# A change to a kernel

A Trainium2 kernel in Tile. Each change is traced through the code before it is run; then its result is given, and at the end why.

## The reference

~~~python
import numpy as np
import jax
import jax.numpy as jnp
def _softmax(x, axis=-1):
    return jax.nn.softmax(x, axis=axis)
def _gelu(x):
    return jax.nn.gelu(x, approximate=True)
def _silu(x):
    return jax.nn.silu(x)
def _sigmoid(x):
    return jax.nn.sigmoid(x)
def _layernorm(x, axis=-1, eps=1e-05):
    m = jnp.mean(x, axis=axis, keepdims=True)
    v = jnp.var(x, axis=axis, keepdims=True)
    return (x - m) / jnp.sqrt(v + eps)
def _scatter_add(tgt, idx, src, axis=0):
    return tgt.at[idx].add(src)
def _segment_sum(src, seg, n):
    return jax.ops.segment_sum(src, seg, n)
kernel_name = 'mk_seq_preln_d1_jaxref_r8_f1b352'
def setup_inputs(seed: int=0):
    np.random.seed(seed)
    _w = jnp.asarray
    def _L0_attn_setup():
        import jax, jax.numpy as jnp
        import numpy as np
        import math
        S = 128
        EPS = 1e-05
        def _rope_seq(x):
            B, L, two, s = x.shape
            half = s // 2
            pos = jnp.arange(L, dtype=jnp.float32)[:, None]
            inv_freq = 10000.0 ** (jnp.arange(half, dtype=jnp.float32) / half)
            sinusoid = pos[..., None] * inv_freq[None, None, :]
            sin = jnp.sin(sinusoid)
            cos = jnp.cos(sinusoid)
            x1, x2 = jnp.split(x, 2, axis=-1)
            return jnp.concatenate([x1 * cos - x2 * sin, x2 * cos + x1 * sin], axis=-1)
        key = jax.random.key(seed)
        ks = jax.random.split(key, 8)
        B, L, D = (8, 128, 128)
        E = 2 * D
        x = jax.random.normal(ks[0], (B, L, D), dtype=jnp.float32)
        g = jnp.ones((1,), dtype=jnp.float32)
        uv_w = jax.random.normal(ks[1], (2 * E + S, D), dtype=jnp.float32) * 0.02
        gamma = jax.random.uniform(ks[2], (2, S), dtype=jnp.float32)
        beta = jax.random.uniform(ks[3], (2, S), dtype=jnp.float32)
        w_rel = jax.random.uniform(ks[4], (2 * L - 1,), dtype=jnp.float32)
        o_w = jax.random.normal(ks[5], (D, E), dtype=jnp.float32) * 0.02
        res_scale = jnp.ones((D,), dtype=jnp.float32)
        return {'x': x, 'g': g, 'uv_w': uv_w, 'gamma': gamma, 'beta': beta, 'w_rel': w_rel, 'o_w': o_w, 'res_scale': res_scale}
    _L0_attn_in = _L0_attn_setup()
    def _L0_ffn_setup():
        import jax, jax.numpy as jnp
        import numpy as np
        B, S, H, F, E, K = (4, 512, 128, 512, 8, 2)
        LN_EPS = 1e-05
        key = jax.random.key(seed)
        kx, kr, k1, k2 = jax.random.split(key, 4)
        x = jax.random.normal(kx, (B, S, H), dtype=jnp.float32)
        gamma = jnp.ones((H,), jnp.float32)
        beta = jnp.zeros((H,), jnp.float32)
        Wr = jax.random.normal(kr, (H, E), jnp.float32) * 0.02
        br = jnp.zeros((E,), jnp.float32)
        W1 = jax.random.normal(k1, (E, H, F), jnp.float32) * (1.0 / np.sqrt(H))
        b1 = jnp.zeros((E, F), jnp.float32)
        W2 = jax.random.normal(k2, (E, F, H), jnp.float32) * (1.0 / np.sqrt(F))
        b2 = jnp.zeros((E, H), jnp.float32)
        return {'x': x, 'gamma': gamma, 'beta': beta, 'Wr': Wr, 'br': br, 'W1': W1, 'b1': b1, 'W2': W2, 'b2': b2}
    _L0_ffn_in = _L0_ffn_setup()
    _d = {'L0_attn_x': _L0_attn_in['x'], 'L0_attn_g': _L0_attn_in['g'], 'L0_attn_uv_w': _L0_attn_in['uv_w'], 'L0_attn_gamma': _L0_attn_in['gamma'], 'L0_attn_beta': _L0_attn_in['beta'], 'L0_attn_w_rel': _L0_attn_in['w_rel'], 'L0_attn_o_w': _L0_attn_in['o_w'], 'L0_attn_res_scale': _L0_attn_in['res_scale'], 'L0_ffn_gamma': _L0_ffn_in['gamma'], 'L0_ffn_beta': _L0_ffn_in['beta'], 'L0_ffn_Wr': _L0_ffn_in['Wr'], 'L0_ffn_br': _L0_ffn_in['br'], 'L0_ffn_W1': _L0_ffn_in['W1'], 'L0_ffn_b1': _L0_ffn_in['b1'], 'L0_ffn_W2': _L0_ffn_in['W2'], 'L0_ffn_b2': _L0_ffn_in['b2']}
    _x0 = _d['L0_attn_x']
    _d['L0_attn_x'] = jax.random.normal(jax.random.fold_in(jax.random.key(seed), 1), (8, 512, 128), dtype=_x0.dtype)
    del _x0
    return _d
def reference(L0_attn_x, L0_attn_g, L0_attn_uv_w, L0_attn_gamma, L0_attn_beta, L0_attn_w_rel, L0_attn_o_w, L0_attn_res_scale, L0_ffn_gamma, L0_ffn_beta, L0_ffn_Wr, L0_ffn_br, L0_ffn_W1, L0_ffn_b1, L0_ffn_W2, L0_ffn_b2):
    def _L0_attn_ref(x, g, uv_w, gamma, beta, w_rel, o_w, res_scale):
        import jax, jax.numpy as jnp
        import numpy as np
        import math
        S = 128
        EPS = 1e-05
        def _rope_seq(x):
            B, L, two, s = x.shape
            half = s // 2
            pos = jnp.arange(L, dtype=jnp.float32)[:, None]
            inv_freq = 10000.0 ** (jnp.arange(half, dtype=jnp.float32) / half)
            sinusoid = pos[..., None] * inv_freq[None, None, :]
            sin = jnp.sin(sinusoid)
            cos = jnp.cos(sinusoid)
            x1, x2 = jnp.split(x, 2, axis=-1)
            return jnp.concatenate([x1 * cos - x2 * sin, x2 * cos + x1 * sin], axis=-1)
        B, L, D = x.shape
        E = (uv_w.shape[0] - S) // 2
        sqrt_s = math.sqrt(S)
        norm = jnp.linalg.norm(x, axis=-1, keepdims=True) * D ** (-0.5)
        xn = x / jnp.maximum(norm, EPS) * g
        uv = jax.nn.silu(xn @ uv_w.T)
        u = uv[..., :E]
        v = uv[..., E:2 * E]
        base = uv[..., 2 * E:]
        base = base[:, :, None, :] * gamma[None, None] + beta
        base = _rope_seq(base)
        q = base[:, :, 0]
        k = base[:, :, 1]
        qk = jnp.einsum('bis,bjs->bij', q, k)
        idx = jnp.arange(L)[None, :] - jnp.arange(L)[:, None] + (L - 1)
        qk = qk + w_rel[idx][None]
        kernel = jnp.square(jax.nn.relu(qk / sqrt_s))
        out = u * jnp.einsum('bij,bje->bie', kernel, v)
        out = out @ o_w.T
        return x * res_scale + out
    def _L0_ffn_ref(x, gamma, beta, Wr, br, W1, b1, W2, b2):
        import jax, jax.numpy as jnp
        import numpy as np
        B, S, H, F, E, K = (4, 512, 128, 512, 8, 2)
        LN_EPS = 1e-05
        residual = x
        mu = jnp.mean(x, axis=-1, keepdims=True)
        var = jnp.var(x, axis=-1, keepdims=True)
        xn = (x - mu) * jax.lax.rsqrt(var + LN_EPS) * gamma + beta
        probs = jax.nn.softmax(xn @ Wr + br, axis=-1)
        scores, idx = jax.lax.top_k(probs, K)
        def expert_fn(w):
            W1_e, b1_e, W2_e, b2_e = w
            return jax.nn.relu(xn @ W1_e + b1_e) @ W2_e + b2_e
        full = jax.lax.map(expert_fn, (W1, b1, W2, b2))
        full = jnp.moveaxis(full, 0, 2)
        c = jnp.einsum('ef,efh->eh', jax.nn.relu(b1), W2) + b2
        c_total = c.sum(axis=0)
        sel_full = jnp.take_along_axis(full, idx[..., None], axis=2)
        c_sel = c[idx]
        output = jnp.sum(scores[..., None] * (sel_full - c_sel + c_total), axis=2)
        return residual + output
    x = L0_attn_x
    x = x + _L0_attn_ref(_layernorm(x, axis=-1), L0_attn_g, L0_attn_uv_w, L0_attn_gamma, L0_attn_beta, L0_attn_w_rel, L0_attn_o_w, L0_attn_res_scale)
    x = x + _L0_ffn_ref(_layernorm(x, axis=-1), L0_ffn_gamma, L0_ffn_beta, L0_ffn_Wr, L0_ffn_br, L0_ffn_W1, L0_ffn_b1, L0_ffn_W2, L0_ffn_b2)
    return x
_drawn_inputs = setup_inputs
def setup_inputs(seed=0):
    import zlib
    import numpy as np
    out = dict(_drawn_inputs(seed))
    spreads = {'L0_attn_res_scale': (1.0, 0.2),
     'L0_ffn_gamma': (1.0, 0.2),
     'L0_ffn_beta': (0.0, 0.1),
     'L0_ffn_br': (0.0, 0.1),
     'L0_ffn_b1': (0.0, 0.1),
     'L0_ffn_b2': (0.0, 0.1)}
    factors = {}
    for name, (base, spread) in spreads.items():
        noise = np.random.default_rng([zlib.crc32(name.encode()), seed]).standard_normal(out[name].shape)
        drawn = base * np.exp(spread * noise) if base else spread * noise
        out[name] = jnp.asarray(drawn.astype(out[name].dtype))
    for name, factor in factors.items():
        out[name] = (out[name] * factor).astype(out[name].dtype)
    return out
~~~

## The kernel

This version passes the check below. Lines that stand in the diff are not repeated here, as marked.

~~~python
# ... lines 1 to 5 stand in the diff
from concourse import mybir
# ... lines 7 to 17 stand in the diff
    tc: tile.TileContext,
    x: bass.AP,
    g: bass.AP,
    uvT: bass.AP,
    gbcols: bass.AP,
    rel: bass.AP,
    owT: bass.AP,
    res_scale: bass.AP,
# ... lines 26 to 58 stand in the diff
        return t
    xs = {0: load_x(0)}
    uv_sb = const.tile([D, uvT.shape[1]], F32, name="uv_sb")
    nc.sync.dma_start(uv_sb, uvT)
    gb_sb = const.tile([P, 8], F32, name="gb_sb")
    nc.sync.dma_start(gb_sb, gbcols)
    g_sb = const.tile([P, 1], F32, name="g_sb")
    nc.sync.dma_start(g_sb, g.to_broadcast([P, 1]))
    cos_sb = const.tile([P, L], F32, name="cos_sb")
    nc.sync.dma_start(cos_sb, cosT)
    sin_sb = const.tile([P, L], F32, name="sin_sb")
    nc.sync.dma_start(sin_sb, sinT)
    rs_sb = const.tile([P, D], F32, name="rs_sb")
    nc.sync.dma_start(rs_sb, res_scale.to_broadcast([P, D]))
    bias_sb = const.tile([P, BW], F32, name="bias_sb")
    nc.sync.dma_start(bias_sb, rel)
    ow_sb = const.tile([P, NEC, D], F32, name="ow_sb")
    nc.sync.dma_start(ow_sb, owT.rearrange("(c p) d -> p c d", p=P))
    fgb_sb = const.tile([P, 2], F32, name="fgb_sb")
    nc.sync.dma_start(fgb_sb, fgb)
    wr_sb = const.tile([D, NE], F32, name="wr_sb")
# ... lines 80 to 104 stand in the diff
        gs = const.tile([P, L], F32, name=f"gs_{j}")
        gb = const.tile([P, L], F32, name=f"gb_{j}")
        tb = work.tile([P, L], F32, tag="rope_t", name=f"rope_tb_{j}")
        nc.vector.tensor_scalar(gc, cos_sb, gb_sb[:, j : j + 1], None, ALU.mult)
        nc.vector.tensor_scalar(gs, sin_sb, gb_sb[:, 2 + j : 3 + j], None, ALU.mult)
        nc.vector.tensor_scalar(tb, cos_sb, gb_sb[:, 4 + j : 5 + j], None, ALU.mult)
        nc.vector.scalar_tensor_tensor(
# ... lines 112 to 166 stand in the diff
                pp, uv_sb[:, col : col + P], xnT, start=True, stop=True
            )
            nc.scalar.activation(dst, pp, AF.Silu)
        bT = work.tile([P, L], F32, tag="bT", name=f"bT_{b}")
# ... lines 171 to 177 stand in the diff
                at = (2 * h + c) * P
                nc.tensor.matmul(
                    pv[:, c, :],
                    xnT[:, at : at + P],
                    uv_sb[:, E : 2 * E],
                    start=True,
# ... lines 184 to 190 stand in the diff
        for j, eng in ((0, nc.vector), (1, nc.gpsimd)):
            gc, gs, gb = rope[j]
            t = work.tile([P, L], F32, tag="rope_t", name=f"rope_t_{b}_{j}")
            r = work.tile([P, L], F32, tag=f"rope_{j}", name=f"rope_{b}_{j}")
            eng.tensor_tensor(r, bT, gc, ALU.mult)
            eng.tensor_tensor(t, bsT, gs, ALU.mult)
            eng.tensor_tensor(r, r, t, ALU.add)
# ... lines 198 to 216 stand in the diff
                nc.tensor.matmul(
                    pav,
                    v[:, jt, c * P : (c + 1) * P],
                    kern[:, jt, :],
                    start=(jt == 0),
                    stop=(jt == NT - 1),
                )
            nc.vector.scalar_tensor_tensor(
                ua[:, c, :], pav, 1.0 / P, u[:, c, :], ALU.mult, ALU.mult
            )
        po = ps.tile([P, NT, D], F32, tag="ps", name=f"pout_{b}")
        for it in range(NT):
            for c in range(NEC):
                nc.tensor.matmul(
                    po[:, it, :],
                    ua[:, c, it * P : (it + 1) * P],
                    ow_sb[:, c, :],
                    start=(c == 0),
                    stop=(c == NEC - 1),
                )
# ... lines 237 to 252 stand in the diff
            nc.tensor.matmul(
                pl[:, c, :], xT[:, c * P : (c + 1) * P], wr_sb, start=True, stop=True
# ... lines 255 to 367 stand in the diff
    angle = np.arange(L, dtype=np.float32)[None, :] * inv_freq[:, None]
    cos = np.cos(angle.astype(np.float64)).astype(np.float32)
    sin = np.sin(angle.astype(np.float64)).astype(np.float32)
    return np.concatenate([cos, cos]), np.concatenate([-sin, sin])
def kernel(
    L0_attn_x,
    L0_attn_g,
    L0_attn_uv_w,
    L0_attn_gamma,
    L0_attn_beta,
    L0_attn_w_rel,
    L0_attn_o_w,
    L0_attn_res_scale,
    L0_ffn_gamma,
    L0_ffn_beta,
    L0_ffn_Wr,
    L0_ffn_br,
    L0_ffn_W1,
    L0_ffn_b1,
    L0_ffn_W2,
    L0_ffn_b2,
):
    import concourse.bacc as bacc
    from concourse.bass_utils import run_bass_kernel_spmd
    B, L, D = L0_attn_x.shape
    S = L0_attn_gamma.shape[1]
    E = (L0_attn_uv_w.shape[0] - S) // 2
    NE, F = L0_ffn_b1.shape
    swap = np.r_[S // 2 : S, 0 : S // 2]
    uvT = np.asarray(L0_attn_uv_w).T
    gamma, beta = np.asarray(L0_attn_gamma).T, np.asarray(L0_attn_beta).T
# ... lines 399 to 404 stand in the diff
        "uvT": np.concatenate([uvT, uvT[:, 2 * E :][:, swap]], 1),
        "gbcols": np.concatenate([gamma, gamma[swap], beta, beta[swap]], 1),
        "rel": np.asarray(L0_attn_w_rel)[at],
        "owT": np.asarray(L0_attn_o_w).T,
        "res_scale": np.reshape(L0_attn_res_scale, (1, D)),
# ... lines 410 to 421 stand in the diff
    args = [
# ... lines 423 to 430 stand in the diff
~~~

## The check

Each version is built for the chip and then run in the instruction-level simulator with its race detector on. The run must end, and the outputs must be finite and agree with the reference within bounds. A version can fail by a data race, a semaphore race, a deadlock, NaN or inf, wrong values, a read of memory that it has not written, or a refusal by the build. The simulator fills memory that was never written with NaN and refuses most reads of bytes that still belong to an earlier tile. Tile gives a tile its slot at its first write; tiles of one tag take their slots in the order in which the code first writes them, while other ready work may be reordered; a deadlock over slots is found when the kernel is built.

## Change 1, to the kernel above

~~~diff
--- before.py
+++ after.py
@@ -1,5 +1,5 @@
 import math
-from contextlib import ExitStack
+from contextlib import ExitStack, nullcontext
 import numpy as np
 import concourse.bass as bass
 import concourse.tile as tile
@@ -7,11 +7,30 @@
 from concourse._compat import with_exitstack
 from concourse.masks import make_identity
 F32 = mybir.dt.float32
+BF16 = mybir.dt.bfloat16
+I32 = mybir.dt.int32
 AF = mybir.ActivationFunctionType
 ALU = mybir.AluOpType
 AX = mybir.AxisListType
 PSUM = bass.MemoryType.PSUM
 P = 128
+T = 256
+def _consts(B, L, NE):
+    n = B * L
+    p = np.arange(P)[:, None]
+    slots = p * (T // P) + np.arange(T // P)[None, :]
+    tiles = 2 * n // T + NE - 1
+    rows = {
+        "tri": (p < np.arange(P)[None, :]),
+        "tok": np.arange(n // P)[None, :] * P + p,
+        "region": np.arange(NE)[None, :] * (n + T) + 0 * p,
+        "expert": np.arange(NE)[None, :] + 0 * p,
+        "desc": NE - np.arange(NE)[None, :] + 0 * p,
+        "slot": slots,
+        "spare": n + slots,
+        "step": np.arange(tiles)[None, :] + 0 * p,
+    }
+    return {k: v.astype(np.float32) for k, v in rows.items()}
 @with_exitstack
 def preln_attn_moe_kernel(
     ctx: ExitStack,
@@ -26,33 +45,39 @@
     fgb: bass.AP,
     wr: bass.AP,
     br: bass.AP,
-    w1: bass.AP,
+    we: bass.AP,
     b1T: bass.AP,
-    w2: bass.AP,
-    b2T: bass.AP,
+    b2: bass.AP,
     cosT: bass.AP,
     sinT: bass.AP,
+    cst: bass.AP,
     out: bass.AP,
+    consts,
 ):
     nc = tc.nc
     B, L, D = x.shape
     E = owT.shape[0]
-    NE, _, F = w1.shape
+    NE = wr.shape[1]
+    NFC = b1T.shape[2]
+    F = NFC * P
     NT = L // P
     NEC = E // P
-    NFC = F // P
     BW = 2 * L - P
     EPS = 1e-5
+    N = B * L
+    J = T // P
+    NSTEPS = 2 * N // T + NE - 1
+    PAY = D + 2
     const = ctx.enter_context(tc.tile_pool(name="const", bufs=1))
     io = ctx.enter_context(tc.tile_pool(name="io", bufs=3))
     work = ctx.enter_context(tc.tile_pool(name="work", bufs=2))
     small = ctx.enter_context(tc.tile_pool(name="small", bufs=3))
     dram = ctx.enter_context(
-        tc.tile_pool(name="dram", bufs=2, space=bass.MemoryType.DRAM)
+        tc.tile_pool(name="dram", bufs=1, space=bass.MemoryType.DRAM)
     )
     ps = ctx.enter_context(tc.tile_pool(name="ps", bufs=3, space=PSUM))
     ps_h = ctx.enter_context(tc.tile_pool(name="ps_h", bufs=3, space=PSUM))
-    ps_o = ctx.enter_context(tc.tile_pool(name="ps_o", bufs=2, space=PSUM))
+    ps_f = ctx.enter_context(tc.tile_pool(name="ps_f", bufs=2, space=PSUM))
     def load_x(b):
         t = io.tile([P, NT, D], F32, tag="x", name=f"x_{b}")
         nc.sync.dma_start(t, x[b].rearrange("(c p) d -> p c d", p=P))
@@ -80,25 +105,40 @@
     nc.sync.dma_start(wr_sb, wr)
     br_sb = const.tile([P, NE], F32, name="br_sb")
     nc.sync.dma_start(br_sb, br.to_broadcast([P, NE]))
+    cst_sb = const.tile([P, cst.shape[1]], F32, name="cst_sb")
+    nc.sync.dma_start(cst_sb, cst)
     b1_sb = const.tile([P, NE, NFC], F32, name="b1_sb")
     nc.sync.dma_start(b1_sb, b1T)
-    b2_sb = const.tile([P, NE], F32, name="b2_sb")
-    nc.sync.dma_start(b2_sb, b2T)
-    w1_sb, w2_sb = [], []
+    b2_sb = const.tile([NE, D], F32, name="b2_sb")
+    nc.sync.dma_start(b2_sb, b2)
+    w2_sb = []
     for e in range(NE):
-        t1 = const.tile([D, F], F32, name=f"w1_{e}")
-        nc.sync.dma_start(t1, w1[e])
-        t2 = const.tile([P, NFC, D], F32, name=f"w2_{e}")
-        nc.sync.dma_start(t2, w2[e].rearrange("(c p) d -> p c d", p=P))
-        w1_sb.append(t1)
-        w2_sb.append(t2)
+        t = const.tile([P, F], F32, name=f"w2_{e}")
+        nc.sync.dma_start(t, we[e][:, F : 2 * F])
+        w2_sb.append(t)
+    def cc(name):
+        at, n = consts[name]
+        return cst_sb[:, at : at + n]
     ident = const.tile([P, P], F32, name="ident")
     make_identity(nc, ident)
-    eps_sb = const.tile([P, 1], F32, name="eps_sb")
-    nc.vector.memset(eps_sb, EPS)
-    desc = const.tile([P, NE], F32, name="desc")
-    for e in range(NE):
-        nc.vector.memset(desc[:, e : e + 1], float(NE - e))
+    ones = const.tile([P, P], F32, name="ones")
+    nc.vector.memset(ones, 1.0)
+    tri_bf = const.tile([P, P], BF16, name="tri_bf")
+    nc.vector.tensor_copy(tri_bf, cc("tri"))
+    ones_bf = const.tile([P, P], BF16, name="ones_bf")
+    nc.vector.memset(ones_bf, 1.0)
+    half = const.tile([P, 2, NT], F32, name="half")
+    nc.vector.memset(half[:, 0, :], -0.5)
+    nc.vector.memset(half[:, 1, :], 0.5)
+    mhalf = const.tile([P, 2, NT], F32, name="mhalf")
+    nc.vector.memset(mhalf, -0.5)
+    base_e = const.tile([P, NT, NE], F32, name="base_e")
+    nc.vector.memset(base_e, math.e)
+    no_rows = const.tile([P, J * PAY], F32, name="no_rows")
+    nc.gpsimd.memset(no_rows, 0.0)
+    nc.sync.dma_start(
+        out[N : N + T].rearrange("(p j) d -> p (j d)", j=J), no_rows[:, : J * D]
+    )
     rope = []
     for j in range(2):
         gc = const.tile([P, L], F32, name=f"gc_{j}")
@@ -112,55 +152,65 @@
             gb, sin_sb, gb_sb[:, 6 + j : 7 + j], tb, ALU.mult, ALU.add
         )
         rope.append((gc, gs, gb))
-    def squares_summed(src, name):
-        sq = work.tile([P, NT, D], F32, tag="sq", name=f"sq_{name}")
-        nc.gpsimd.tensor_tensor(sq, src, src, ALU.mult)
-        ss = small.tile([P, NT], F32, tag="ss", name=f"ss_{name}")
-        nc.vector.tensor_reduce(ss, sq, AX.X, ALU.add)
-        return ss
-    def layernorm(dst, src, name):
-        mean = small.tile([P, NT], F32, tag="mean", name=f"mean_{name}")
-        nc.vector.tensor_reduce(mean, src, AX.X, ALU.add)
-        nc.vector.tensor_scalar(mean, mean, 1.0 / D, None, ALU.mult)
-        for c in range(NT):
-            nc.vector.tensor_scalar(
-                dst[:, c, :], src[:, c, :], mean[:, c : c + 1], None, ALU.subtract
-            )
-        rstd = squares_summed(dst, name)
-        nc.scalar.activation(rstd, rstd, AF.Sqrt, bias=eps_sb, scale=1.0 / D)
-        nc.vector.reciprocal(rstd, rstd)
-        for c in range(NT):
-            nc.vector.tensor_scalar(
-                dst[:, c, :], dst[:, c, :], rstd[:, c : c + 1], None, ALU.mult
-            )
-    def transposed(src, name):
-        pt = ps.tile([P, L], F32, tag="ps", name=f"pt_{name}")
-        for c in range(NT):
-            nc.tensor.transpose(pt[:, c * P : (c + 1) * P], src[:, c, :], ident)
+    rows = dram.tile([NE * (N + T), PAY], F32, name="rows")
+    def moments(src, name):
+        st = small.tile([P, NT, 6], F32, tag="st", name=f"st_{name}")
+        mv = small.tile([P, NT, 2], F32, tag="mv", name=f"mv_{name}")
+        for c in range(NT):
+            nc.vector.bn_stats(st[:, c, :], src[:, c, :])
+        for c in range(NT):
+            nc.vector.bn_aggr(mv[:, c, :], st[:, c, :])
+        return mv[:, :, 0], mv[:, :, 1]
+    def transposed(src, pool, name):
+        pt = pool.tile([P, L], F32, tag="ps", name=f"pt_{name}")
+        for c in range(NT):
+            nc.tensor.transpose(pt[:, c * P : (c + 1) * P], src(c), ident)
         return pt
+    def narrow(name):
+        return small.tile([P, NT], F32, tag=name.rsplit("_", 1)[0], name=name)
     def attention(b):
         x_t = xs.pop(b)
         if b + 1 < B:
             xs[b + 1] = load_x(b + 1)
-        xl = work.tile([P, NT, D], F32, tag="xl", name=f"xl_{b}")
-        layernorm(xl, x_t, f"a{b}")
-        nrm = squares_summed(xl, f"n{b}")
-        nc.scalar.activation(nrm, nrm, AF.Sqrt, scale=1.0 / D)
+        mean, var = moments(x_t, f"a{b}")
+        pw = small.tile([P, 2, NT], F32, tag="pw", name=f"pw_{b}")
+        nc.vector.tensor_scalar(pw[:, 0, :], var, EPS, None, ALU.add)
+        nc.vector.tensor_copy(pw[:, 1, :], var)
+        nc.gpsimd.tensor_tensor(pw, pw, half, ALU.pow)
+        rstd = pw[:, 0, :]
+        nrm = narrow(f"nrm_{b}")
+        nc.vector.tensor_tensor(nrm, rstd, pw[:, 1, :], ALU.mult)
         nc.vector.tensor_scalar(nrm, nrm, EPS, None, ALU.max)
         nc.vector.reciprocal(nrm, nrm)
+        nc.vector.scalar_tensor_tensor(nrm, nrm, g_sb, rstd, ALU.mult, ALU.mult)
         xn = work.tile([P, NT, D], F32, tag="xn", name=f"xn_{b}")
         for c in range(NT):
             nc.vector.tensor_scalar(
-                xn[:, c, :], xl[:, c, :], nrm[:, c : c + 1], g_sb, ALU.mult, ALU.mult
+                xn[:, c, :],
+                x_t[:, c, :],
+                mean[:, c : c + 1],
+                nrm[:, c : c + 1],
+                ALU.subtract,
+                ALU.mult,
+            )
+        pt = transposed(lambda c: xn[:, c, :], ps, f"a{b}")
+        xnT = work.tile([P, L], F32, tag="xnT", name=f"xnT_{b}")
+        nc.scalar.copy(xnT, pt)
+        xl = work.tile([P, NT, D], F32, tag="xl", name=f"xl_{b}")
+        for c in range(NT):
+            nc.vector.tensor_scalar(
+                xl[:, c, :],
+                x_t[:, c, :],
+                mean[:, c : c + 1],
+                rstd[:, c : c + 1],
+                ALU.subtract,
+                ALU.mult,
             )
         xr = work.tile([P, NT, D], F32, tag="xr", name=f"xr_{b}")
         nc.gpsimd.tensor_tensor(
             xr, xl, rs_sb.unsqueeze(1).to_broadcast([P, NT, D]), ALU.mult
         )
         nc.gpsimd.tensor_tensor(xr, xr, x_t, ALU.add)
-        pt = transposed(xn, f"a{b}")
-        xnT = work.tile([P, L], F32, tag="xnT", name=f"xnT_{b}")
-        nc.vector.tensor_copy(xnT, pt)
         def projected(col, dst, name):
             pp = ps.tile([P, L], F32, tag="ps", name=name)
             nc.tensor.matmul(
@@ -171,7 +221,7 @@
         projected(2 * E, bT, f"pb_{b}")
         bsT = work.tile([P, L], F32, tag="bsT", name=f"bsT_{b}")
         projected(2 * E + P, bsT, f"pbs_{b}")
-        v = work.tile([P, NT, E], F32, tag="v", name=f"v_{b}", bufs=1)
+        v = work.tile([P, NT, E], F32, tag="v", name=f"v_{b}")
         for h in range(NT // 2):
             pv = ps.tile([P, 2, E], F32, tag="ps", name=f"pv_{b}_{h}")
             for c in range(2):
@@ -184,7 +234,7 @@
                     stop=True,
                 )
             nc.scalar.activation(v[:, 2 * h : 2 * h + 2, :], pv, AF.Silu)
-        u = work.tile([P, NEC, L], F32, tag="u", name=f"u_{b}", bufs=1)
+        u = work.tile([P, NEC, L], F32, tag="u", name=f"u_{b}")
         for c in range(NEC):
             projected(c * P, u[:, c, :], f"pu_{b}_{c}")
         qk = []
@@ -198,19 +248,23 @@
             eng.tensor_tensor(r, r, gb, ALU.add)
             qk.append(r)
         q, k = qk
-        kern = work.tile([P, NT, L], F32, tag="kern", name=f"kern_{b}", bufs=1)
+        kern = work.tile([P, NT, L], F32, tag="kern", name=f"kern_{b}")
         for jt in range(NT):
             psc = ps.tile([P, L], F32, tag="ps", name=f"psc_{b}_{jt}")
             nc.tensor.matmul(
                 psc, k[:, jt * P : (jt + 1) * P], q, start=True, stop=True
             )
-            at = L - P - jt * P
             t = work.tile([P, L], F32, tag="sc", name=f"sc_{b}_{jt}")
-            nc.vector.tensor_tensor(t, psc, bias_sb[:, at : at + L], ALU.add)
-            nc.vector.scalar_tensor_tensor(
-                kern[:, jt, :], t, 0.0, t, ALU.max, ALU.mult
-            )
-        ua = work.tile([P, NEC, L], F32, tag="ua", name=f"ua_{b}", bufs=1)
+            if jt < 2:
+                at = L - P - jt * P
+                nc.vector.tensor_tensor(t, psc, bias_sb[:, at : at + L], ALU.add)
+                nc.vector.scalar_tensor_tensor(
+                    kern[:, jt, :], t, 0.0, t, ALU.max, ALU.mult
+                )
+            else:
+                nc.scalar.activation(t, psc, AF.Relu, bias=bias_sb[:, 0:1])
+                nc.gpsimd.tensor_tensor(kern[:, jt, :], t, t, ALU.mult)
+        ua = work.tile([P, NEC, L], F32, tag="ua", name=f"ua_{b}")
         for c in range(NEC):
             pav = ps.tile([P, L], F32, tag="ps", name=f"pav_{b}_{c}")
             for jt in range(NT):
@@ -237,16 +291,35 @@
         x1 = work.tile([P, NT, D], F32, tag="x1", name=f"x1_{b}")
         nc.vector.tensor_tensor(x1, po, xr, ALU.add)
         return x1
-    def route(b, x1):
-        res = work.tile([P, NT, D], F32, tag="res", name=f"res_{b}")
-        layernorm(res, x1, f"r{b}")
-        xn = work.tile([P, NT, D], F32, tag="fxn", name=f"fxn_{b}")
-        layernorm(xn, res, f"f{b}")
-        nc.gpsimd.tensor_tensor(res, res, x1, ALU.add)
-        pt = transposed(xn, f"f{b}")
+    def over_experts(t):
+        return t.unsqueeze(2).to_broadcast([P, NT, NE])
+    def over_tokens(t):
+        return t.unsqueeze(1).to_broadcast([P, NT, NE])
+    seen0 = const.tile([P, NE], BF16, name="seen0")
+    nc.vector.memset(seen0, 0.0)
+    def route(b, x1, seen, c_total):
+        mean, var = moments(x1, f"r{b}")
+        pw = small.tile([P, 2, NT], F32, tag="pwr", name=f"pwr_{b}")
+        nc.vector.tensor_scalar(pw[:, 0, :], var, EPS, None, ALU.add)
+        nc.vector.tensor_scalar(
+            pw[:, 1, :], var, 1.0 + EPS, EPS * EPS, ALU.mult, ALU.add
+        )
+        nc.gpsimd.tensor_tensor(pw, pw, mhalf, ALU.pow)
+        rstd = pw[:, 0, :]
+        pay = work.tile([P, NT, 2, PAY], F32, tag="pay", name=f"pay_{b}")
+        for c in range(NT):
+            nc.vector.tensor_scalar(
+                pay[:, c, :, :D],
+                x1[:, c, :].unsqueeze(1).to_broadcast([P, 2, D]),
+                mean[:, c : c + 1],
+                pw[:, 1, c : c + 1],
+                ALU.subtract,
+                ALU.mult,
+            )
+        pt = transposed(lambda c: pay[:, c, 0, :D], ps, f"f{b}")
         xT = work.tile([P, L], F32, tag="fxT", name=f"fxT_{b}")
-        nc.vector.tensor_scalar(
-            xT, pt, fgb_sb[:, 0:1], fgb_sb[:, 1:2], ALU.mult, ALU.add
+        nc.scalar.activation(
+            xT, pt, AF.Identity, bias=fgb_sb[:, 1:2], scale=fgb_sb[:, 0:1]
         )
         pl = ps.tile([P, NT, NE], F32, tag="ps", name=f"pl_{b}")
         for c in range(NT):
@@ -255,113 +328,270 @@
             )
         def wide(name):
             return small.tile([P, NT, NE], F32, tag=name, name=f"{name}_{b}")
-        def narrow(name):
-            return small.tile([P, NT], F32, tag=name, name=f"{name}_{b}")
-        def over_experts(t):
-            return t.unsqueeze(2).to_broadcast([P, NT, NE])
-        def over_tokens(t):
-            return t.unsqueeze(1).to_broadcast([P, NT, NE])
         p = wide("probs")
         nc.vector.tensor_tensor(p, pl, over_tokens(br_sb), ALU.add)
-        m = narrow("lmax")
+        m = narrow(f"lmax_{b}")
         nc.vector.tensor_reduce(m, p, AX.X, ALU.max)
         nc.vector.tensor_tensor(p, p, over_experts(m), ALU.subtract)
-        nc.scalar.activation(p, p, AF.Exp)
-        s = narrow("lsum")
+        nc.gpsimd.tensor_tensor(p, base_e, p, ALU.pow)
+        s = narrow(f"lsum_{b}")
         nc.vector.tensor_reduce(s, p, AX.X, ALU.add)
         nc.vector.reciprocal(s, s)
         nc.vector.tensor_tensor(p, p, over_experts(s), ALU.mult)
-        def first_max(t, name):
-            m = narrow(f"{name}_m")
+        one = small.tile([P, 2, NT, NE], F32, tag="one", name=f"one_{b}")
+        scores = []
+        def first_max(t, k):
+            m = narrow(f"top{k}m_{b}")
             nc.vector.tensor_reduce(m, t, AX.X, ALU.max)
-            one = wide(f"{name}_one")
-            nc.vector.tensor_tensor(one, t, over_experts(m), ALU.is_equal)
-            nc.vector.tensor_tensor(one, one, over_tokens(desc), ALU.mult)
-            at = narrow(f"{name}_at")
-            nc.vector.tensor_reduce(at, one, AX.X, ALU.max)
-            nc.vector.tensor_tensor(one, one, over_experts(at), ALU.is_equal)
-            return one
-        one1 = first_max(p, "top1")
+            o = one[:, k]
+            nc.vector.tensor_tensor(o, t, over_experts(m), ALU.is_equal)
+            nc.vector.tensor_tensor(o, o, over_tokens(cc("desc")), ALU.mult)
+            at = narrow(f"top{k}at_{b}")
+            nc.vector.tensor_reduce(at, o, AX.X, ALU.max)
+            nc.vector.tensor_tensor(o, o, over_experts(at), ALU.is_equal)
+            scores.append(m)
+            return o
+        one1 = first_max(p, 0)
         rest = wide("rest")
         nc.vector.scalar_tensor_tensor(rest, one1, -2.0, p, ALU.mult, ALU.add)
-        one2 = first_max(rest, "top2")
-        gate = wide("gate")
-        nc.vector.tensor_tensor(gate, one1, one2, ALU.add)
-        nc.vector.tensor_tensor(gate, gate, p, ALU.mult)
-        pg = ps.tile([P, L], F32, tag="ps", name=f"pg_{b}")
-        for c in range(NT):
-            nc.tensor.transpose(pg[:NE, c * P : (c + 1) * P], gate[:, c, :], ident)
-        gT = work.tile([NE, L], F32, tag="gT", name=f"gT_{b}")
-        nc.vector.tensor_copy(gT, pg[:NE, :])
-        g_dram = dram.tile([NE, L], F32, tag="g_dram", name=f"g_dram_{b}")
-        nc.sync.dma_start(g_dram, gT)
-        return xT, gT, g_dram, res
+        first_max(rest, 1)
+        for k in range(2):
+            nc.scalar.copy(pay[:, :, k, D], scores[k])
+            nc.scalar.copy(pay[:, :, k, D + 1], cc("tok")[:, b * NT : (b + 1) * NT])
+        mask = small.tile([P, NT, NE], BF16, tag="mask", name=f"mask_{b}")
+        nc.vector.tensor_tensor(mask, one[:, 0], one[:, 1], ALU.add)
+        before = small.tile([P, NT + 1, NE], BF16, tag="before", name=f"before_{b}")
+        nc.vector.tensor_copy(before[:, 0, :], seen)
+        for c in range(NT):
+            nc.vector.tensor_tensor(
+                before[:, c + 1, :], before[:, c, :], mask[:, c, :], ALU.add
+            )
+        pr = ps.tile([P, NT, NE], F32, tag="ps", name=f"pr_{b}")
+        nc.tensor.matmul(pr, tri_bf, mask, start=True, stop=False)
+        nc.tensor.matmul(pr, ones_bf, before[:, :NT, :], start=False, stop=True)
+        place = wide("place")
+        nc.vector.tensor_tensor(place, pr, over_tokens(cc("region")), ALU.add)
+        for k in range(2):
+            nc.vector.tensor_tensor(one[:, k], one[:, k], place, ALU.mult)
+        atf = small.tile([P, 2 * NT], F32, tag="atf", name=f"atf_{b}")
+        nc.vector.tensor_reduce(
+            atf, one.rearrange("p k c e -> p (k c) e"), AX.X, ALU.add
+        )
+        at = small.tile([P, 2 * NT], I32, tag="at", name=f"at_{b}")
+        nc.vector.tensor_copy(at, atf)
+        for c in range(NT):
+            for k in range(2):
+                nc.gpsimd.indirect_dma_start(
+                    out=rows[:, :],
+                    out_offset=bass.IndirectOffsetOnAxis(
+                        ap=at[:, k * NT + c : k * NT + c + 1], axis=0
+                    ),
+                    in_=pay[:, c, k, :],
+                    in_offset=None,
+                )
+        ab = small.tile([P, 2, NT], F32, tag="ab", name=f"ab_{b}")
+        nc.vector.tensor_scalar(ab[:, 0, :], rstd, 1.0, None, ALU.add)
+        nc.vector.scalar_tensor_tensor(
+            ab[:, 1, :], mean, -1.0, rstd, ALU.mult, ALU.mult
+        )
+        ss = narrow(f"ssum_{b}")
+        nc.vector.tensor_tensor(ss, scores[0], scores[1], ALU.add)
+        y0 = io.tile([P, NT, D], F32, tag="y0", name=f"y0_{b}", bufs=2)
+        for c in range(NT):
+            nc.scalar.activation(
+                y0[:, c, :],
+                x1[:, c, :],
+                AF.Identity,
+                bias=ab[:, 1, c : c + 1],
+                scale=ab[:, 0, c : c + 1],
+            )
+            nc.vector.scalar_tensor_tensor(
+                y0[:, c, :], c_total, ss[:, c : c + 1], y0[:, c, :], ALU.mult, ALU.add
+            )
+        nc.sync.dma_start(
+            out[b * L : (b + 1) * L].rearrange("(c p) d -> p c d", p=P), y0
+        )
+        return before[:, NT, :]
     def own_terms():
         rb1 = const.tile([P, NE, NFC], F32, name="rb1")
         nc.vector.tensor_scalar(rb1, b1_sb, 0.0, None, ALU.max)
-        pc = ps.tile([P, NE], F32, tag="ps", name="pc")
+        c_row = const.tile([1, NE * D], F32, name="c_row")
+        for h in range(NE * D // 512):
+            pc = ps.tile([1, 512], F32, tag="ps", name=f"pc_{h}")
+            for i in range(512 // D):
+                e = h * (512 // D) + i
+                for c in range(NFC):
+                    nc.tensor.matmul(
+                        pc[:, i * D : (i + 1) * D],
+                        rb1[:, e, c : c + 1],
+                        w2_sb[e][:, c * P : (c + 1) * P],
+                        start=(c == 0),
+                        stop=(c == NFC - 1),
+                    )
+            nc.vector.tensor_copy(c_row[:, h * 512 : (h + 1) * 512], pc)
+        pt = ps.tile([P, NE], F32, tag="ps", name="pct")
         for e in range(NE):
-            for c in range(NFC):
+            nc.tensor.matmul(
+                pt[:, e : e + 1],
+                c_row[:, e * D : (e + 1) * D],
+                ones[0:1, 0:1],
+                start=True,
+                stop=True,
+            )
+        cT = const.tile([P, NE], F32, name="cT")
+        nc.vector.tensor_copy(cT, pt)
+        pb = ps.tile([P, D], F32, tag="ps", name="pcb")
+        for e in range(NE):
+            nc.tensor.matmul(
+                pb,
+                ones[0:1, :],
+                c_row[:, e * D : (e + 1) * D],
+                start=(e == 0),
+                stop=False,
+            )
+        nc.tensor.matmul(pb, ones[0:NE, :], b2_sb, start=False, stop=True)
+        c_total = const.tile([P, D], F32, name="c_total")
+        nc.vector.tensor_copy(c_total, pb)
+        return cT, c_total
+    def plan(seen, cT):
+        pn = ps.tile([P, NE], F32, tag="ps", name="pn")
+        nc.tensor.matmul(pn, ones_bf, seen, start=True, stop=True)
+        n = const.tile([P, NE], F32, name="n_rows")
+        nc.vector.tensor_copy(n, pn)
+        ni = const.tile([P, NE], I32, name="n_int")
+        nc.vector.tensor_scalar(ni, n, float(T - 1), None, ALU.add)
+        sh = int(math.log2(T))
+        nc.vector.tensor_scalar(ni, ni, sh, None, ALU.arith_shift_right)
+        steps = const.tile([P, NE], F32, name="n_steps")
+        nc.vector.tensor_copy(steps, ni)
+        end = const.tile([P, NE], F32, name="step_end")
+        nc.vector.tensor_tensor_scan(end, ones[:, :NE], steps, 0.0, ALU.mult, ALU.add)
+        first = const.tile([P, NE], F32, name="step_first")
+        nc.vector.tensor_tensor(first, end, steps, ALU.subtract)
+        what = const.tile([P, 4, NE], F32, name="what")
+        nc.vector.scalar_tensor_tensor(
+            what[:, 0, :], cc("expert"), float(N // T + 1), first, ALU.mult, ALU.subtract
+        )
+        nc.vector.tensor_copy(what[:, 1, :], cc("expert"))
+        nc.vector.tensor_copy(what[:, 2, :], cT)
+        nc.vector.scalar_tensor_tensor(
+            what[:, 3, :], first, float(T), n, ALU.mult, ALU.add
+        )
+        step = cc("step")
+        def wide(t):
+            return t.unsqueeze(2).to_broadcast([P, NSTEPS, NE])
+        def long(t):
+            return t.unsqueeze(1).to_broadcast([P, NSTEPS, NE])
+        mine = const.tile([P, NSTEPS, NE], F32, name="mine")
+        tmp = const.tile([P, NSTEPS, NE], F32, name="mine_t")
+        nc.vector.tensor_tensor(mine, wide(step), long(first), ALU.is_ge)
+        nc.vector.tensor_tensor(tmp, wide(step), long(end), ALU.is_lt)
+        nc.vector.tensor_tensor(mine, mine, tmp, ALU.mult)
+        got = const.tile([P, 5, NSTEPS], F32, name="got")
+        nc.vector.tensor_reduce(got[:, 4, :], mine, AX.X, ALU.add)
+        for i in range(4):
+            nc.vector.tensor_tensor(tmp, mine, long(what[:, i, :]), ALU.mult)
+            nc.vector.tensor_reduce(got[:, i, :], tmp, AX.X, ALU.add)
+        nc.vector.tensor_tensor(got[:, 4, :], got[:, 4, :], step, ALU.mult)
+        nc.vector.tensor_tensor(got[:, 0, :], got[:, 0, :], got[:, 4, :], ALU.add)
+        nc.vector.scalar_tensor_tensor(
+            got[:, 3, :], got[:, 4, :], -float(T), got[:, 3, :], ALU.mult, ALU.add
+        )
+        behind = const.tile([P, NE], I32, name="behind")
+        nc.vector.tensor_tensor(behind, n, cc("region"), ALU.add)
+        for e in range(NE):
+            row = nc.sync.value_load(
+                behind[0:1, e : e + 1], min_val=e * (N + T), max_val=e * (N + T) + N
+            )
+            nc.sync.dma_start(
+                rows[bass.ds(row, T), :].rearrange("(p j) d -> p (j d)", j=J), no_rows
+            )
+        where = const.tile([P, 2, NSTEPS], I32, name="where")
+        nc.vector.tensor_copy(where, got[:, 0:2, :])
+        return where, got[:, 2, :], got[:, 3, :]
+    loads = []
+    def expert_step(s, where, corr, used):
+        with tc.issue_after(loads[-2].ins) if s > 1 else nullcontext():
+            block = nc.sync.value_load(
+                where[0:1, 0, s : s + 1], min_val=0, max_val=NE * (N // T + 1) - 1
+            )
+            e = nc.sync.value_load(where[0:1, 1, s : s + 1], min_val=0, max_val=NE - 1)
+        xs_t = io.tile([P, J, PAY], F32, tag="xs", name=f"xs_{s}")
+        nc.sync.dma_start(
+            xs_t, rows[bass.ds(block * T, T), :].rearrange("(p j) d -> p j d", j=J)
+        )
+        w = io.tile([P, we.shape[2]], F32, tag="we", name=f"we_{s}")
+        loads.append(
+            nc.sync.dma_start(w, we[bass.ds(e, 1)].rearrange("o p f -> (o p) f"))
+        )
+        mask = small.tile([P, J], I32, tag="own", name=f"own_{s}")
+        nc.vector.tensor_scalar(mask, cc("slot"), used[:, s : s + 1], None, ALU.is_lt)
+        tof = small.tile([P, J], F32, tag="tof", name=f"tof_{s}")
+        nc.vector.tensor_copy(tof, cc("spare"))
+        nc.vector.copy_predicated(tof, mask, xs_t[:, :, D + 1])
+        to = small.tile([P, J], I32, tag="to", name=f"to_{s}")
+        nc.vector.tensor_copy(to, tof)
+        px = ps_f.tile([P, T], F32, tag="pf", name=f"px_{s}")
+        for j in range(J):
+            nc.tensor.transpose(px[:, j * P : (j + 1) * P], xs_t[:, j, :D], ident)
+        xT = work.tile([P, T], F32, tag="xT", name=f"xT_{s}")
+        nc.vector.tensor_scalar(
+            xT, px, fgb_sb[:, 0:1], fgb_sb[:, 1:2], ALU.mult, ALU.add
+        )
+        h = work.tile([P, NFC, T], F32, tag="h", name=f"h_{s}")
+        for i in range(NFC // 2):
+            ph = ps_h.tile([P, 2, T], F32, tag="ph", name=f"ph_{s}_{i}")
+            for c in range(2 * i, 2 * i + 2):
                 nc.tensor.matmul(
-                    pc[:, e : e + 1],
-                    w2_sb[e][:, c, :],
-                    rb1[:, e, c : c + 1],
-                    start=(c == 0),
-                    stop=(c == NFC - 1),
+                    ph[:, c % 2, :],
+                    w[:, c * P : (c + 1) * P],
+                    xT,
+                    start=True,
+                    stop=True,
                 )
-        cT = const.tile([P, NE], F32, name="cT")
-        nc.vector.tensor_tensor(cT, pc, b2_sb, ALU.add)
-        tot = const.tile([P, 1], F32, name="c_total")
-        nc.vector.tensor_reduce(tot, cT, AX.X, ALU.add)
-        dT = const.tile([P, NE], F32, name="dT")
-        nc.vector.tensor_tensor(dT, b2_sb, cT, ALU.subtract)
-        nc.vector.tensor_scalar(dT, dT, tot, None, ALU.add)
-        pd = ps.tile([P, P], F32, tag="ps", name="pd")
-        nc.tensor.transpose(pd[:NE, :], dT, ident)
-        d = const.tile([NE, P], F32, name="d_sb")
-        nc.vector.tensor_copy(d, pd[:NE, :])
-        return d
-    def experts(b, xT, gT, g_dram, res):
-        acc = work.tile([P, L], F32, tag="acc", name=f"acc_{b}")
-        pd = ps.tile([P, L], F32, tag="ps", name=f"pdt_{b}")
-        nc.tensor.matmul(pd, d_sb, gT, start=True, stop=True)
-        nc.vector.tensor_copy(acc, pd)
-        for e in range(NE):
-            gate_b = io.tile([P, L], F32, tag="gate_b", name=f"gate_b_{b}_{e}", bufs=4)
-            nc.sync.dma_start(gate_b, g_dram[e : e + 1, :].to_broadcast([P, L]))
-            h = work.tile([P, NFC, L], F32, tag="h", name=f"h_{b}_{e}")
-            for c in range(NFC):
-                ph = ps_h.tile([P, L], F32, tag="ph", name=f"ph_{b}_{e}_{c}")
-                nc.tensor.matmul(
-                    ph, w1_sb[e][:, c * P : (c + 1) * P], xT, start=True, stop=True
+            for c in range(2 * i, 2 * i + 2):
+                nc.scalar.activation(
+                    h[:, c, :],
+                    ph[:, c % 2, :],
+                    AF.Relu,
+                    bias=w[:, 2 * F + c : 2 * F + c + 1],
                 )
-                nc.scalar.activation(
-                    h[:, c, :], ph, AF.Relu, bias=b1_sb[:, e, c : c + 1]
-                )
-            po = ps_o.tile([P, L], F32, tag="po", name=f"po_{b}_{e}")
-            for c in range(NFC):
-                nc.tensor.matmul(
-                    po,
-                    w2_sb[e][:, c, :],
-                    h[:, c, :],
-                    start=(c == 0),
-                    stop=(c == NFC - 1),
-                )
-            t = work.tile([P, L], F32, tag="gated", name=f"gated_{b}_{e}")
-            nc.vector.tensor_tensor(t, po, gate_b, ALU.mult)
-            nc.gpsimd.tensor_tensor(acc, acc, t, ALU.add)
-        py = ps.tile([P, NT, D], F32, tag="ps", name=f"py_{b}")
-        for c in range(NT):
-            nc.tensor.transpose(py[:, c, :], acc[:, c * P : (c + 1) * P], ident)
-        y = io.tile([P, NT, D], F32, tag="y", name=f"y_{b}")
-        nc.vector.tensor_tensor(y, py, res, ALU.add)
-        nc.sync.dma_start(out[b].rearrange("(c p) d -> p c d", p=P), y)
-    routed = route(0, attention(0))
-    d_sb = own_terms()
+        py = ps_f.tile([P, T], F32, tag="pf", name=f"py_{s}")
+        for c in range(NFC):
+            nc.tensor.matmul(
+                py,
+                w[:, F + c * P : F + (c + 1) * P],
+                h[:, c, :],
+                start=(c == 0),
+                stop=(c == NFC - 1),
+            )
+        yT = work.tile([P, T], F32, tag="yT", name=f"yT_{s}")
+        nc.vector.tensor_scalar(yT, py, corr[:, s : s + 1], None, ALU.subtract)
+        pz = ps_f.tile([P, J, D], F32, tag="pf", name=f"pz_{s}")
+        for j in range(J):
+            nc.tensor.transpose(pz[:, j, :], yT[:, j * P : (j + 1) * P], ident)
+        y = io.tile([P, J, D], F32, tag="y", name=f"y_{s}")
+        nc.vector.tensor_tensor(
+            y, pz, xs_t[:, :, D : D + 1].to_broadcast([P, J, D]), ALU.mult
+        )
+        for j in range(J):
+            nc.gpsimd.indirect_dma_start(
+                out=out[:, :],
+                out_offset=bass.IndirectOffsetOnAxis(ap=to[:, j : j + 1], axis=0),
+                in_=y[:, j, :],
+                in_offset=None,
+                compute_op=ALU.add,
+            )
+    seen = seen0
+    x1 = attention(0)
+    cT, c_total = own_terms()
     for b in range(B):
-        ahead = route(b + 1, attention(b + 1)) if b + 1 < B else None
-        experts(b, *routed)
-        routed = ahead
+        ahead = attention(b + 1) if b + 1 < B else None
+        seen = route(b, x1, seen, c_total)
+        x1 = ahead
+    planned = plan(seen, cT)
+    for s in range(NSTEPS):
+        expert_step(s, *planned)
 def _rope_tables(L, S):
     half = S // 2
     inv_freq = (10000.0 ** (np.arange(half) / half)).astype(np.float32)
@@ -399,6 +629,13 @@
     at = np.arange(P)[:, None] - np.arange(2 * L - P)[None, :] + 2 * L - 1 - P
     at = np.minimum(at, L0_attn_w_rel.shape[0] - 1)
     cos, sin = _rope_tables(L, S)
+    b1T = np.reshape(L0_ffn_b1, (NE, F // P, P)).transpose(2, 0, 1)
+    w2 = np.reshape(L0_ffn_W2, (NE, F // P, P, D)).transpose(0, 2, 1, 3)
+    tables = _consts(B, L, NE)
+    consts, col = {}, 0
+    for name, t in tables.items():
+        consts[name] = (col, t.shape[1])
+        col += t.shape[1]
     arrays = {
         "x": L0_attn_x,
         "g": np.reshape(L0_attn_g, (1, 1)),
@@ -410,12 +647,14 @@
         "fgb": np.stack([L0_ffn_gamma, L0_ffn_beta], 1),
         "wr": L0_ffn_Wr,
         "br": np.reshape(L0_ffn_br, (1, NE)),
-        "w1": L0_ffn_W1,
-        "b1T": np.reshape(L0_ffn_b1, (NE, F // P, P)).transpose(2, 0, 1),
-        "w2": L0_ffn_W2,
-        "b2T": np.asarray(L0_ffn_b2).T,
+        "we": np.concatenate(
+            [L0_ffn_W1, w2.reshape(NE, P, -1), b1T.transpose(1, 0, 2)], 2
+        ),
+        "b1T": b1T,
+        "b2": L0_ffn_b2,
         "cosT": cos,
         "sinT": sin,
+        "cst": np.concatenate(list(tables.values()), 1),
     }
     arrays = {f"in_{n}": np.ascontiguousarray(a) for n, a in arrays.items()}
     nc = bacc.Bacc("TRN2", target_bir_lowering=False, num_devices=1)
@@ -423,8 +662,10 @@
         nc.dram_tensor(n, a.shape, mybir.dt.from_np(a.dtype), kind="ExternalInput").ap()
         for n, a in arrays.items()
     ]
-    args.append(nc.dram_tensor("out_x", (B, L, D), F32, kind="ExternalOutput").ap())
+    args.append(
+        nc.dram_tensor("out_x", (B * L + T, D), F32, kind="ExternalOutput").ap()
+    )
     with tile.TileContext(nc) as tc:
-        preln_attn_moe_kernel(tc, *args)
+        preln_attn_moe_kernel(tc, *args, consts)
     r = run_bass_kernel_spmd(nc, [arrays], core_ids=[0])
-    return r.results[0]["out_x"]
+    return r.results[0]["out_x"][: B * L].reshape(B, L, D)
~~~

### Trace

1. Hunks in order.
   - Imports, `T = 256`, `_consts`: one host table of 227 columns.
   - Arguments: `we` [8,128,1028] packs W1, W2 and b1; `out` becomes [4096+256,128]; `dram` goes to bufs=1; `ps_o` becomes `ps_f`.
   - Const loads: `cst_sb`, `b2_sb` [8,128], `w2_sb`; new constants `ones`, `tri_bf`, `half`, `base_e`, `no_rows`; a zero DMA to `out[N:N+T]`.
   - `rows` DRAM tile [34816,130]; `moments` replaces `layernorm`.
   - Attention: gpsimd `pow`; v, u, kern, ua double-buffered; a Relu path for `jt >= 2`.
   - `route`: one-hot, ranks, scatter into `rows`, base output `y0`.
   - `own_terms`, `plan`, `expert_step`, driver loop, host packing.

2. Can a constant bias stand for `jt >= 2`? L=512 and w_rel has 255 entries. The host index is `p - col + 895`, capped at 254. For j >= 256 and i <= 511, j-i+511 >= 256, so every index clamps to 254. Column 0 gives 895+p, also 254. Relu then `t*t` equals max(t,0)*t. Closed.

3. Norms. `half` is -0.5 then 0.5, so `pw` holds rstd and sqrt(var), and `nrm` is rstd*sqrt(var), the RMS of the normalised row. `xn` is (x-mean)*rstd*g/nrm, as the reference. In `route`, two layernorms compose to (var + eps*(var+eps))^-1/2, which is `var*(1+EPS)+EPS*EPS` under `mhalf`. The softmax becomes `base_e ** p` with p <= 0, hence finite. The pow operands are all in SBUF, so gpsimd's lack of PSUM access does not matter. Values hold.

4. Ranks. `tri` is p < m, so the first matmul counts earlier partitions in chunk c. The second adds the column sums of `before[:, c]`. One group, start=True then start=False, covers the same 32 columns. Does bf16 lose counts? A partition contributes at most 32 tokens per expert over 8 batches, exact in bf16; PSUM is fp32. `mask` is formed before `one` is multiplied by `place`, and `rest` reads `one1` earlier still. The largest row is 7*4352+4095, below 2^24. Exact.

5. `before[:, NT, :]` is carried into the next `route` as `seen`. Tag `before` has three slots: batch 0 slot 0, batch 1 slot 1, batch 3 slot 0 again, long after batch 1 read batch 0. `x1` has two slots: x1_0 and x1_1 are live together; x1_2 reuses slot 0 after `route(0)` has read it. `mv` goes a0, a1, r0, a2, and a0's last readers precede a2's stats in code. No cycle.

6. Does a step read unwritten rows? Region e starts at 4352e; tokens fill n_e rows; `rows[bass.ds(row, T), :]` zeroes n_e..n_e+255. The last block ends at most at n_e+255. n_e=0 gives no step, yet block 0 of expert 0 is zeroed for idle steps. With n_e=4096 the fill ends at 4352, the region's edge. All rows a step reads have a writer.

7. Step tables. NSTEPS = 32+7 = 39; the sum of floor((n+255)/256) is at most (8192+2040)/256 = 39.97, so 39. `what[0]` = 17e - first, plus step: the block index, max 135, ending at row 34816. `used` = n - (s-first)*256. An idle step has `mine` zero: block 0, expert 0, used 0, so every slot picks `spare` rows 4096..4351, which were zeroed first and are cut off on the host. The shift by 8 acts on an int32 holding n+255. Counts agree.

8. Expert arithmetic. xs_t row is p*2+j, matching `slot`. Payload xn has no gamma or beta; `xT` applies them per partition. `w[:, F + c*P ...]` is W2 chunk c as [f,d]; bias column 2F+c is b1. `corr` is relu(b1)@W2 per d on partitions, without b2, which cancels in sel_full - c_sel. `c_total` adds b2 through `ones[0:NE]`. `y0` is x1*(1+rstd) - mean*rstd + ss*c_total. This matches the reference.

9. PSUM. `ps` 3, `ps_h` 3 with [P,2,256] fp32 = 2048 bytes, `ps_f` 2: eight banks. In `ph` and `pc` a second start clears the bank's bits, but the earlier group is already complete, and the Trainium skill's PSUM page says such a start clears bits, not data. Sound.

10. SBUF. Work slots total about 55,360 bytes, doubled 110,720. io: x 6144, y0 4096, xs 3120, we 12336, y 3072, about 28.8 KB. const is about 54 KB and small about 4 KB. The sum, near 198 KB, leaves some 15 KB under about 212,800. It fits.

11. Registers and order on sync. Every step makes two `value_load`s; from s=2 on, `issue_after(loads[-2].ins)` puts them behind the weight load of step s-2, itself an earlier sync instruction. The edge points backwards in program order, so no cycle arises, and it bounds live registers.

12. Duplicate indices inside one accumulate DMA? The Trainium skill's DMA page says a repeated index loses addends. Within a block of one expert a token appears once, and spare rows differ by slot. Distinct.

13. Are accumulates ordered? The same page warns that an accumulate beside another write of the same bytes loses data unless the earlier semaphore is awaited. A token's two experts add from different steps, and `y0` is a sync-queue DMA. No written wait exists; the order has to come from Tile's access history. The accumulates all name `out[:, :]`, which overlaps every `y0` slice of that one tensor, so they are chained as WAW to the stores and to each other; likewise the scatters, which name `rows[:, :]`, and the zero fills after them, while the reads of `rows`, which is a tile, follow both as RAW. For `rows` this is clear. For `out`, a plain DRAM tensor, the chain rests on Tile tracking its APs as it does tiles; no printed line denies it.

14. Forecast. Indices, values, space and slots all close. The riskiest access is `compute_op=ALU.add` into `out` after the `y0` stores, closed by every such instruction naming overlapping ranges of one tensor under Tile's WAW tracking. The remaining doubt is a data race there. A pass is expected.

Verdict before the run: it passes the check (chance of passing: 73 in 100).

### Result

The version passed the check.

## Why change 1 passed

A near version produced NaN or inf:

~~~text
NonfiniteError: rows_162 has 20670 nan elements, 62.109375%
~~~

From that version to this one:

~~~diff
--- before.py
+++ after.py
@@ -24,5 +24,5 @@
         "tri": (p < np.arange(P)[None, :]),
         "tok": np.arange(n // P)[None, :] * P + p,
-        "region": np.arange(NE)[None, :] * n + 0 * p,
+        "region": np.arange(NE)[None, :] * (n + T) + 0 * p,
         "expert": np.arange(NE)[None, :] + 0 * p,
         "desc": NE - np.arange(NE)[None, :] + 0 * p,
@@ -135,8 +135,9 @@
     base_e = const.tile([P, NT, NE], F32, name="base_e")
     nc.vector.memset(base_e, math.e)
-    spare = const.tile([P, D], F32, name="spare")
-    nc.vector.memset(spare, 0.0)
-    for j in range(J):
-        nc.sync.dma_start(out[N + j * P : N + (j + 1) * P], spare)
+    no_rows = const.tile([P, J * PAY], F32, name="no_rows")
+    nc.gpsimd.memset(no_rows, 0.0)
+    nc.sync.dma_start(
+        out[N : N + T].rearrange("(p j) d -> p (j d)", j=J), no_rows[:, : J * D]
+    )
     rope = []
     for j in range(2):
@@ -152,5 +153,5 @@
         )
         rope.append((gc, gs, gb))
-    rows = dram.tile([NE * N, PAY], F32, name="rows")
+    rows = dram.tile([NE * (N + T), PAY], F32, name="rows")
     def moments(src, name):
         st = small.tile([P, NT, 6], F32, tag="st", name=f"st_{name}")
@@ -470,5 +471,5 @@
         what = const.tile([P, 4, NE], F32, name="what")
         nc.vector.scalar_tensor_tensor(
-            what[:, 0, :], cc("expert"), float(N // T), first, ALU.mult, ALU.subtract
+            what[:, 0, :], cc("expert"), float(N // T + 1), first, ALU.mult, ALU.subtract
         )
         nc.vector.tensor_copy(what[:, 1, :], cc("expert"))
@@ -497,4 +498,13 @@
             got[:, 3, :], got[:, 4, :], -float(T), got[:, 3, :], ALU.mult, ALU.add
         )
+        behind = const.tile([P, NE], I32, name="behind")
+        nc.vector.tensor_tensor(behind, n, cc("region"), ALU.add)
+        for e in range(NE):
+            row = nc.sync.value_load(
+                behind[0:1, e : e + 1], min_val=e * (N + T), max_val=e * (N + T) + N
+            )
+            nc.sync.dma_start(
+                rows[bass.ds(row, T), :].rearrange("(p j) d -> p (j d)", j=J), no_rows
+            )
         where = const.tile([P, 2, NSTEPS], I32, name="where")
         nc.vector.tensor_copy(where, got[:, 0:2, :])
@@ -504,5 +514,5 @@
         with tc.issue_after(loads[-2].ins) if s > 1 else nullcontext():
             block = nc.sync.value_load(
-                where[0:1, 0, s : s + 1], min_val=0, max_val=NE * N // T - 1
+                where[0:1, 0, s : s + 1], min_val=0, max_val=NE * (N // T + 1) - 1
             )
             e = nc.sync.value_load(where[0:1, 1, s : s + 1], min_val=0, max_val=NE - 1)
~~~

The easiest place to break is the tail of each expert's last block. An `expert_step` reads 256 whole rows through `rows[bass.ds(block * T, T), :]`, but the scatters write only as many rows as that expert has tokens, which the inputs decide.

What holds it is the loop over `behind` in `plan`. It loads the first free row, n plus `cc("region")`, and stores `no_rows` over the next 256 rows. The last block ends at most 255 rows past the expert's count, so every row read has a writer. The `n + T` pitch in `region`, the `NE * (N + T)` rows and the factor `N // T + 1` give that fill room, even for an expert holding all 4096 tokens.

The near version has no such fill. Its message fits exactly: 20670 / 130 = 159 rows, and 33280 elements make one block, 256 rows of 130; 20670 / 33280 is 62.109375%. So 97 rows were written and 159 were not, likely an expert's last block. The deciding rule is the check's: never-written memory holds NaN.

Padding slots are sent to the `spare` rows, which the host cuts off. Whether leftover finite bytes there would spoil a chip's result is not run.

The trace in hindsight. Step 6 decided it: it asks "Does a step read unwritten rows?" and closes with the fill, the bound n_e+255 and the case n_e=4096, all of which recount correctly. Step 7's 39 steps also recount. Its block maximum of 135, ending at row 34816, is only the bound in `max_val`: an expert has at most 16 blocks, so the last one a step can read is 119 + 15 = 134, ending at row 34560. That slip is on the safe side.

Step 14 ranks the accumulate into `out` as riskiest, while the near run broke at the block tail that step 6 had closed. Step 13 left the order of writes to `out` resting on an assumption about how Tile tracks a plain DRAM tensor, and step 11's bound on live registers is likewise assumed. The pass settles both for the checker on this build; it does not show the chip's behaviour.

To carry over. When a change reads fixed-size blocks from a buffer filled by a data-dependent scatter, check that some line writes the tail past each count, and that the region is large enough for that write at the largest count.
